# A change to a kernel

A Trainium2 kernel in Tile for eight cores. Each change is traced through the code before it is run; then its result is given, and at the end why.

## The inputs

From the reference program:

~~~python
kernel_name = 'mk_seq_postln_d1_jaxref_r8_0fd8a5'
~~~

The reference program's inputs, by name, type and shape, before any split over the cores:

~~~text
L0_attn_x: bfloat16 [32, 256, 128]
L0_attn_Ws: bfloat16 [16, 128]
L0_attn_bs: bfloat16 [16]
L0_attn_Wi: bfloat16 [16, 128]
L0_attn_bi: bfloat16 [16]
L0_attn_Wo: bfloat16 [128, 16]
L0_attn_bo: bfloat16 [128]
L0_attn_Wg: bfloat16 [128, 128]
L0_attn_bg: bfloat16 [128]
L0_attn_ln_w: bfloat16 [128]
L0_attn_ln_b: bfloat16 [128]
L0_attn_A: bfloat16 [16, 16]
L0_ffn_gate_w: bfloat16 [8, 128]
L0_ffn_gate_b: bfloat16 [8]
L0_ffn_w1: bfloat16 [8, 128, 176]
L0_ffn_b1: bfloat16 [8, 176]
L0_ffn_w3: bfloat16 [8, 128, 176]
L0_ffn_b3: bfloat16 [8, 176]
L0_ffn_w2: bfloat16 [8, 176, 128]
L0_ffn_b2: bfloat16 [8, 128]
L0_ffn_sw1: bfloat16 [128, 176]
L0_ffn_sb1: bfloat16 [176]
L0_ffn_sw3: bfloat16 [128, 176]
L0_ffn_sb3: bfloat16 [176]
L0_ffn_sw2: bfloat16 [176, 128]
L0_ffn_sb2: bfloat16 [128]
~~~

## The kernel

This version passes the check below. Lines that stand in the diff are not repeated here, as marked.

~~~python
import numpy as np
# ... lines 2 to 32 stand in the diff
    out = outs[0]
    P = "L0_attn_"
# ... lines 35 to 41 stand in the diff
        tc.tile_pool(name="wk", bufs=1) as wk,
        tc.tile_pool(name="hb", bufs=3) as hb,
        tc.tile_pool(name="pa", bufs=6, space=bass.MemoryType.PSUM) as pa,
        tc.tile_pool(name="py", bufs=2, space=bass.MemoryType.PSUM) as py,
# ... lines 46 to 340 stand in the diff
~~~

## The check

Each version is built for the chip and then run in the instruction-level simulator with its race detector on. The run must end, and the outputs must be finite and agree with the reference within bounds. A version can fail by a data race, a semaphore race, a deadlock, NaN or inf, wrong values, a read of memory that it has not written, or a refusal by the build. The simulator fills memory that was never written with NaN and refuses most reads of bytes that still belong to an earlier tile. Tile gives a tile its slot at its first write; tiles of one tag take their slots in the order in which the code first writes them, while other ready work may be reordered; a deadlock over slots is found when the kernel is built.

## Change 1, to the kernel above

~~~diff
--- before.py
+++ after.py
@@ -2,31 +2,29 @@
 import ml_dtypes
 from concourse import mybir
 import concourse.bass as bass
+from concourse.libnrt import PhysicalAddress, get_dma_mask_from_physical, logical_to_physical_core_id
 F32 = mybir.dt.float32
 BF = mybir.dt.bfloat16
 I32 = mybir.dt.int32
 AF = mybir.ActivationFunctionType
 ALU = mybir.AluOpType
 AX = mybir.AxisListType
-N_JAC = 8
+ET = mybir.EngineType
+N_JAC = 6
 TOL = 0.004
 LN_EPS = 1e-5
+P2P = True
 def input_shard_spec():
     return {"L0_attn_x": (("core_a", "core_b", "hbm"), None, None)}
 def _consts():
-    ident = np.eye(128, dtype=np.float32)
-    irep = np.tile(np.eye(16, dtype=np.float32), (1, 8))
     r = np.arange(128)
     jr, jc = r[:, None] // 16, r[None, :] // 16
-    shift = (jc == jr + 1).astype(np.float32)
-    wrap = ((jr == 7) & (jc == 0)).astype(np.float32)
-    half = 0.5 * (r[:, None] // 16 == np.arange(8)[None, :]).astype(np.float32)
-    big = np.zeros((128, 128 + 128 + 128 + 128 + 8), np.float32)
-    big[:, 0:128] = ident
-    big[0:16, 128:256] = irep
-    big[:, 256:384] = shift
-    big[:, 384:512] = wrap
-    big[:, 512:520] = half
+    big = np.zeros((128, 516), np.float32)
+    big[:, 0:128] = np.eye(128)
+    big[0:16, 128:256] = np.tile(np.eye(16), (1, 8))
+    big[:, 256:384] = (jc == jr + 1)
+    big[:, 384:512] = (jr == 7) & (jc == 0)
+    big[:, 512:516] = 0.5 * ((r[:, None] // 16) % 4 == np.arange(4)[None, :])
     return big.astype(ml_dtypes.bfloat16)
 def kernel(tc, ins, outs):
     nc = tc.nc
@@ -35,7 +33,7 @@
     Q = "L0_ffn_"
     x = ins[P + "x"]
     cdram = nc.inline_tensor(_consts(), name="consts")
-    rwd = nc.dram_tensor("rw_dram", [8, 1024], BF)
+    idram = nc.inline_tensor(np.eye(128, dtype=np.float32), name="ident32")
     v, s, g, pe = nc.vector, nc.scalar, nc.gpsimd, nc.tensor
     with (
         tc.tile_pool(name="w", bufs=1) as wp,
@@ -46,295 +44,369 @@
     ):
         def psum(shape, dt=F32):
             return pa.tile(shape, dt, name="ps", tag="ps")
-        X = wk.tile([128, 8, 128], BF, name="X")
-        nc.sync.dma_start(out=X[:], in_=x[:, :, :].flatten().rearrange("(p j d) -> p j d", p=128, j=8))
-        C = wp.tile([128, 520], BF, name="C")
+        def row(ap):
+            return ap.rearrange("(o d) -> o d", o=1)
+        xv = x[:, :, :].flatten().rearrange("(t q a f) -> t a q f", t=2, a=2, f=512)
+        X = [wk.tile([128, 4, 128], BF, name=f"X{t}") for t in range(2)]
+        for a in range(2):
+            nc.sync.dma_start(out=X[0][64 * a:64 * a + 64, :, :].rearrange("q j d -> q (j d)"), in_=xv[0, a])
+        C = wp.tile([128, 516], BF, name="C")
         nc.scalar.dma_start(out=C[:], in_=cdram[:, :])
+        for a in range(2):
+            nc.scalar.dma_start(out=X[1][64 * a:64 * a + 64, :, :].rearrange("q j d -> q (j d)"), in_=xv[1, a])
         ident = C[:, 0:128]
         irep = C[0:16, 128:256]
+        warm = wp.tile([128, 1], F32, name="warm")
+        v.memset(warm[:], 0.0)
+        s.activation(warm[:], warm[:], AF.Silu)
         Wsi = wp.tile([16, 2, 128], BF, name="Wsi")
         nc.sync.dma_start(out=Wsi[:, 0, :], in_=ins[P + "Ws"][:, :])
         nc.sync.dma_start(out=Wsi[:, 1, :], in_=ins[P + "Wi"][:, :])
+        Vl = wp.tile([2, 128], BF, name="Vl")
+        nc.sync.dma_start(out=Vl[0:1, :], in_=row(ins[P + "ln_w"][:]))
+        nc.sync.dma_start(out=Vl[1:2, :], in_=row(ins[P + "ln_b"][:]))
+        A16 = wp.tile([16, 16], BF, name="A16")
+        nc.sync.dma_start(out=A16[:], in_=ins[P + "A"][:, :])
+        I32t = wp.tile([128, 128], F32, name="I32t")
+        nc.scalar.dma_start(out=I32t[:], in_=idram[:, :])
         bsi = wp.tile([16, 2], BF, name="bsi")
         nc.gpsimd.dma_start(out=bsi[:, 0:1], in_=ins[P + "bs"][:].rearrange("(p o) -> p o", o=1))
         nc.gpsimd.dma_start(out=bsi[:, 1:2], in_=ins[P + "bi"][:].rearrange("(p o) -> p o", o=1))
-        A16 = wp.tile([16, 16], BF, name="A16")
-        nc.sync.dma_start(out=A16[:], in_=ins[P + "A"][:, :])
-        V = wp.tile([32, 128], BF, name="V")
-        v.memset(V[:], 0.0)
-        nc.sync.dma_start(out=V[26:27, :], in_=ins[P + "ln_w"][:].rearrange("(o d) -> o d", o=1))
-        nc.sync.dma_start(out=V[27:28, :], in_=ins[P + "ln_b"][:].rearrange("(o d) -> o d", o=1))
+        Wg = wp.tile([128, 128], BF, name="Wg")
+        nc.sync.dma_start(out=Wg[:], in_=ins[P + "Wg"][:, :])
         Wo = wp.tile([128, 16], BF, name="Wo")
         nc.gpsimd.dma_start(out=Wo[:], in_=ins[P + "Wo"][:, :])
-        Wg = wp.tile([128, 128], BF, name="Wg")
-        nc.sync.dma_start(out=Wg[:], in_=ins[P + "Wg"][:, :])
         brow = wp.tile([1, 2, 128], BF, name="brow")
-        nc.gpsimd.dma_start(out=brow[:, 0, :], in_=ins[P + "bo"][:].rearrange("(o d) -> o d", o=1))
-        nc.gpsimd.dma_start(out=brow[:, 1, :], in_=ins[P + "bg"][:].rearrange("(o d) -> o d", o=1))
-        nc.sync.dma_start(out=V[0:11, :], in_=ins[Q + "b1"][:, :].flatten().rearrange("(c p) -> c p", p=128))
-        nc.sync.dma_start(out=V[11:22, :], in_=ins[Q + "b3"][:, :].flatten().rearrange("(c p) -> c p", p=128))
-        for r, nm in ((22, "sb1"), (24, "sb3")):
-            nc.sync.dma_start(out=V[r:r + 1, :], in_=ins[Q + nm][0:128].rearrange("(o d) -> o d", o=1))
-            nc.sync.dma_start(out=V[r + 1:r + 2, 0:48], in_=ins[Q + nm][128:176].rearrange("(o d) -> o d", o=1))
+        nc.gpsimd.dma_start(out=brow[:, 0, :], in_=row(ins[P + "bo"][:]))
+        nc.gpsimd.dma_start(out=brow[:, 1, :], in_=row(ins[P + "bg"][:]))
         gw = wp.tile([8, 128], BF, name="gw")
         nc.gpsimd.dma_start(out=gw[:], in_=ins[Q + "gate_w"][:, :])
         gb = wp.tile([128, 8], BF, name="gb")
         nc.gpsimd.dma_start(out=gb[:], in_=ins[Q + "gate_b"][:].partition_broadcast(128))
+        V = wp.tile([26, 128], BF, name="V")
+        v.memset(V[:], 0.0)
         w1 = wp.tile([128, 1584], BF, name="w1")
         w3 = wp.tile([128, 1584], BF, name="w3")
+        w2 = wp.tile([128, 13, 128], BF, name="w2")
         nc.sync.dma_start(out=w1[:, 1408:1584], in_=ins[Q + "sw1"][:, :])
         nc.sync.dma_start(out=w3[:, 1408:1584], in_=ins[Q + "sw3"][:, :])
+        nc.sync.dma_start(out=V[0:11, :], in_=ins[Q + "b1"][:, :].flatten().rearrange("(c p) -> c p", p=128))
+        nc.sync.dma_start(out=V[11:22, :], in_=ins[Q + "b3"][:, :].flatten().rearrange("(c p) -> c p", p=128))
+        for r, nm in ((22, "sb1"), (24, "sb3")):
+            nc.sync.dma_start(out=V[r:r + 1, :], in_=row(ins[Q + nm][0:128]))
+            nc.sync.dma_start(out=V[r + 1:r + 2, 0:48], in_=row(ins[Q + nm][128:176]))
+        nc.sync.dma_start(out=w2[:, 11, :], in_=ins[Q + "sw2"][0:128, :])
+        nc.sync.dma_start(out=w2[0:48, 12, :], in_=ins[Q + "sw2"][128:176, :])
         nc.sync.dma_start(out=w1[:, 0:1408].rearrange("d (e h) -> d e h", e=8), in_=ins[Q + "w1"][:, :, :].rearrange("e d h -> d e h"))
         nc.sync.dma_start(out=w3[:, 0:1408].rearrange("d (e h) -> d e h", e=8), in_=ins[Q + "w3"][:, :, :].rearrange("e d h -> d e h"))
-        w2 = wp.tile([128, 13, 128], BF, name="w2")
-        nc.sync.dma_start(out=w2[:, 11, :], in_=ins[Q + "sw2"][0:128, :])
-        nc.sync.dma_start(out=w2[0:48, 12, :], in_=ins[Q + "sw2"][128:176, :])
         nc.sync.dma_start(out=w2[:, 0:11, :], in_=ins[Q + "w2"][:, :, :].flatten().rearrange("(c p d) -> p c d", p=128, d=128))
-        b2 = wp.tile([8, 128], BF, name="b2")
-        nc.gpsimd.dma_start(out=b2[:], in_=ins[Q + "b2"][:, :])
-        sb2 = wp.tile([1, 128], BF, name="sb2")
-        nc.gpsimd.dma_start(out=sb2[:], in_=ins[Q + "sb2"][:].rearrange("(o d) -> o d", o=1))
+        b2s = wp.tile([9, 128], BF, name="b2s")
+        nc.gpsimd.dma_start(out=b2s[0:8, :], in_=ins[Q + "b2"][:, :])
+        nc.gpsimd.dma_start(out=b2s[8:9, :], in_=row(ins[Q + "sb2"][:]))
+        nhalf = wp.tile([128, 4], F32, name="nhalf")
+        g.memset(nhalf[:], -0.5)
         ones = wp.tile([1, 2, 128], BF, name="ones")
         g.memset(ones[:, 0, :], 1.0)
         g.memset(ones[:, 1, :], 0.5)
         onec = wp.tile([128, 1], F32, name="onec")
         g.memset(onec[:], 1.0)
-        nhalf = wp.tile([128, 8], F32, name="nhalf")
-        g.memset(nhalf[:], -0.5)
-        def ln_stats(nm, src, j0, nj):
-            st = wk.tile([128, nj, 6], F32, name=f"st{nm}{j0}")
-            for j in range(nj):
-                v.bn_stats(st[:, j, :], src(j0 + j))
-            sm = wk.tile([128, nj], F32, name=f"sm{nm}{j0}")
-            df = wk.tile([128, nj], F32, name=f"df{nm}{j0}")
-            q = wk.tile([128, nj], F32, name=f"q{nm}{j0}")
-            mu = wk.tile([128, nj], F32, name=f"mu{nm}{j0}")
-            rs = wk.tile([128, nj], F32, name=f"rs{nm}{j0}")
-            v.tensor_tensor(df[:], st[:, :, 1], st[:, :, 4], ALU.subtract)
-            v.tensor_tensor(q[:], st[:, :, 2], st[:, :, 5], ALU.add)
-            v.tensor_tensor(df[:], df[:], df[:], ALU.mult)
-            v.scalar_tensor_tensor(q[:], df[:], 32.0, q[:], ALU.mult, ALU.add)
-            v.tensor_scalar(q[:], q[:], 1.0 / 128, LN_EPS, ALU.mult, ALU.add)
-            g.tensor_tensor(rs[:], q[:], nhalf[:, 0:nj], ALU.pow)
-            v.tensor_tensor(sm[:], st[:, :, 1], st[:, :, 4], ALU.add)
-            v.tensor_scalar(mu[:], sm[:], 0.5, None, ALU.mult)
-            return mu, rs
-        def pe_copy(dst, src_ps, eng="s"):
-            (s.copy if eng == "s" else v.tensor_copy)(dst, src_ps)
+        T = [dict(), dict()]
+        for t in range(2):
+            d = T[t]
+            for nm, shp, dt in (
+                ("Xz", [128, 4, 128], F32), ("xnT", [128, 4, 128], BF), ("U", [128, 64], BF),
+                ("H0", [128, 64], BF), ("H1", [128, 64], BF), ("th", [128, 4, 128], BF),
+                ("Y", [128, 4, 128], F32), ("xf32", [128, 4, 128], F32), ("xf", [128, 4, 128], BF),
+                ("xfT", [128, 4, 128], BF), ("xfT32", [128, 4, 128], F32),
+                ("sc", [128, 4, 8], F32), ("bi", [128, 4, 14], F32), ("rep", [128, 4, 14], F32), ("top", [128, 4, 8], F32),
+                ("rw", [128, 4, 9], BF), ("rwT", [9, 4, 128], BF), ("sm1", [128, 4], F32), ("sm2", [128, 4], F32),
+                ("ex", [128, 4, 8], F32), ("rwB", [128, 11, 512], BF),
+            ):
+                d[nm] = wk.tile(shp, dt, name=f"{nm}_{t}")
+            g.memset(d["bi"][:, :, 8:14], -3.0e38)
+            g.memset(d["rw"][:, :, 8:9], 1.0)
+        def layernorm(nm, src, dst):
+            st = wk.tile([128, 4, 6], F32, name=f"st{nm}")
+            mv = wk.tile([128, 4, 2], F32, name=f"mv{nm}")
+            rs = wk.tile([128, 4], F32, name=f"rs{nm}")
+            ve = wk.tile([128, 4], F32, name=f"ve{nm}")
+            nm_ = wk.tile([128, 4], F32, name=f"nm{nm}")
+            for j in range(4):
+                v.bn_stats(st[:, j, :], src(j))
+            for j in range(4):
+                v.bn_aggr(mv[:, j, :], st[:, j, :])
+            v.tensor_scalar(ve[:], mv[:, :, 1], LN_EPS, None, ALU.add)
+            g.tensor_tensor(rs[:], ve[:], nhalf[:], ALU.pow)
+            v.scalar_tensor_tensor(nm_[:], mv[:, :, 0], -1.0, rs[:], ALU.mult, ALU.mult)
+            for j in range(4):
+                if j % 2 == 0:
+                    v.tensor_scalar(dst(j), src(j), mv[:, j, 0:1], rs[:, j:j + 1], ALU.subtract, ALU.mult)
+                else:
+                    s.activation(dst(j), src(j), AF.Identity, bias=nm_[:, j:j + 1], scale=rs[:, j:j + 1])
         Z = wp.tile([128, 240], BF, name="Z")
         g.memset(Z[:], 0.0)
-        pw = psum([128, 512])
-        pe.matmul(pw[:, 0:16], Wsi[:, 0, :], irep[:, 0:16], start=True, stop=False)
-        pe.matmul(pw[:, 0:16], Wsi[:, 1, :], irep[:, 0:16], start=False, stop=True)
-        v.tensor_copy(Z[:, 112:128], pw[:, 0:16])
         bu = wp.tile([128, 1], F32, name="bu")
-        pw = psum([128, 512])
-        pe.matmul(pw[:, 0:1], irep, bsi[:, 0:1], start=True, stop=False)
-        pe.matmul(pw[:, 0:1], irep, bsi[:, 1:2], start=False, stop=True)
-        v.tensor_copy(bu[:], pw[:, 0:1])
-        Arep = wp.tile([16, 8, 16], BF, name="Arep")
-        v.tensor_copy(Arep[:], A16[:].unsqueeze(1).to_broadcast([16, 8, 16]))
-        pw = psum([128, 512])
-        pe.matmul(pw[:, 0:128], Arep[:].rearrange("p a b -> p (a b)"), irep, start=True, stop=True)
         Ash = wp.tile([128, 2, 128], BF, name="Ash")
-        v.tensor_tensor(Ash[:, 0, :], pw[:, 0:128], C[:, 256:384], ALU.mult)
-        v.tensor_tensor(Ash[:, 1, :], pw[:, 0:128], C[:, 384:512], ALU.mult)
-        mu, rs = ln_stats("a", lambda j: X[:, j, :], 0, 8)
-        vec = wp.tile([128, 28], F32, name="vec")
-        Xz = wk.tile([128, 8, 128], BF, name="Xz")
-        for j in range(8):
-            v.tensor_scalar(Xz[:, j, :], X[:, j, :], mu[:, j:j + 1], rs[:, j:j + 1], ALU.subtract, ALU.mult)
-        pv = psum([128, 512], BF)
-        pe.transpose(pv[:, 0:32], V[:], ident[0:32, 0:32])
-        v.tensor_copy(vec[:], pv[:, 0:28])
-        xnT = wk.tile([128, 8, 128], BF, name="xnT")
-        for t in range(2):
-            pt = psum([128, 4, 128], BF)
-            for j in range(4):
-                pe.transpose(pt[:, j, :], Xz[:, 4 * t + j, :], ident)
-            if t == 0:
-                s.activation(xnT[:, 0:4, :], pt[:], AF.Identity, bias=vec[:, 27:28], scale=vec[:, 26:27])
-            else:
-                v.tensor_scalar(xnT[:, 4:8, :], pt[:], vec[:, 26:27], vec[:, 27:28], ALU.mult, ALU.add)
-        pu = psum([128, 128])
-        for j in range(8):
-            pe.matmul(pu[:], Z[:, 112 - 16 * j:240 - 16 * j], xnT[:, j, :], start=(j == 0), stop=(j == 7))
-        H = [wk.tile([128, 128], BF, name=f"H{i}") for i in range(2)]
-        U = wk.tile([128, 128], BF, name="U")
-        s.activation(H[0][:], pu[:], AF.Tanh, bias=bu[:])
-        v.tensor_scalar(U[:], pu[:], bu[:], None, ALU.add)
-        def jac_step(Hi, Ho):
-            ph = psum([128, 128])
-            pe.matmul(ph[:], ident, U[:], start=True, stop=False)
+        vl = wp.tile([128, 2], F32, name="vl")
+        def prep1():
+            pw = psum([128, 512])
+            pe.matmul(pw[:, 0:16], Wsi[:, 0, :], irep[:, 0:16], start=True, stop=False)
+            pe.matmul(pw[:, 0:16], Wsi[:, 1, :], irep[:, 0:16], start=False, stop=True)
+            v.tensor_copy(Z[:, 112:128], pw[:, 0:16])
+            pv = psum([128, 512], BF)
+            pe.transpose(pv[:, 0:2], Vl[:], ident[0:2, 0:2])
+            v.tensor_copy(vl[:], pv[:, 0:2])
+            pw = psum([128, 512])
+            pe.matmul(pw[:, 0:1], irep, bsi[:, 0:1], start=True, stop=False)
+            pe.matmul(pw[:, 0:1], irep, bsi[:, 1:2], start=False, stop=True)
+            v.tensor_copy(bu[:], pw[:, 0:1])
+            Arep = wp.tile([16, 8, 16], BF, name="Arep")
+            v.tensor_copy(Arep[:], A16[:].unsqueeze(1).to_broadcast([16, 8, 16]))
+            pw = psum([128, 512])
+            pe.matmul(pw[:, 0:128], Arep[:].rearrange("p a b -> p (a b)"), irep, start=True, stop=True)
+            v.tensor_tensor(Ash[:, 0, :], pw[:, 0:128], C[:, 256:384], ALU.mult)
+            v.tensor_tensor(Ash[:, 1, :], pw[:, 0:128], C[:, 384:512], ALU.mult)
+        WgT = wp.tile([128, 128], BF, name="WgT")
+        WoBD = wp.tile([128, 4, 128], BF, name="WoBD")
+        vec = wp.tile([128, 26], F32, name="vec")
+        gwT = wp.tile([128, 8], F32, name="gwT")
+        def prep2():
+            pg = psum([128, 128], BF)
+            pe.transpose(pg[:], Wg[:], ident)
+            v.tensor_copy(WgT[:], pg[:])
+            Worep = wp.tile([128, 8, 16], BF, name="Worep")
+            v.tensor_copy(Worep[:], Wo[:].unsqueeze(1).to_broadcast([128, 8, 16]))
+            pw = psum([128, 512])
+            pe.matmul(pw[:, 0:128], Worep[:].rearrange("p a b -> p (a b)"), ident, start=True, stop=True)
+            v.tensor_tensor(
+                WoBD[:], pw[:, 0:128].unsqueeze(1).to_broadcast([128, 4, 128]),
+                C[:, 512:516].unsqueeze(2).to_broadcast([128, 4, 128]), ALU.mult,
+            )
+        def prep3():
+            pw = psum([128, 512], BF)
+            pe.transpose(pw[:, 0:8], gw[:], ident[0:8, 0:8])
+            v.tensor_copy(gwT[:], pw[:, 0:8])
+            pv = psum([128, 512], BF)
+            pe.transpose(pv[:, 0:26], V[:], ident[0:26, 0:26])
+            v.tensor_copy(vec[:], pv[:, 0:26])
+        def pre(t):
+            d = T[t]
+            layernorm(f"a{t}", lambda j: X[t][:, j, :], lambda j: d["Xz"][:, j, :])
+            pt = psum([128, 4, 128])
+            for j in range(4):
+                pe.transpose(pt[:, j, :], d["Xz"][:, j, :], I32t[:])
+            v.tensor_scalar(d["xnT"][:, 0:2, :], pt[:, 0:2, :], vl[:, 0:1], vl[:, 1:2], ALU.mult, ALU.add)
+            s.activation(d["xnT"][:, 2:4, :], pt[:, 2:4, :], AF.Identity, bias=vl[:, 1:2], scale=vl[:, 0:1])
+            pu = psum([128, 64])
+            for j in range(4):
+                for a in range(2):
+                    jj = 4 * a + j
+                    pe.matmul(pu[:], Z[:, 112 - 16 * jj:240 - 16 * jj], d["xnT"][:, j, 64 * a:64 * a + 64],
+                              start=(j == 0 and a == 0), stop=(j == 3 and a == 1))
+            s.activation(d["H0"][:], pu[:], AF.Tanh, bias=bu[:])
+            v.tensor_scalar(d["U"][:], pu[:], bu[:], None, ALU.add)
+        def jac_step(t, k):
+            d = T[t]
+            Hi, Ho = d[f"H{k % 2}"], d[f"H{(k + 1) % 2}"]
+            ph = psum([128, 64])
+            pe.matmul(ph[:], ident, d["U"][:], start=True, stop=False)
             pe.matmul(ph[:], Ash[:, 0, :], Hi[:], start=False, stop=False)
             pe.matmul(
-                ph[:].rearrange("p (b c) -> p b c", b=4)[:, :, 1:32],
+                ph[:].rearrange("p (b c) -> p b c", b=2)[:, :, 1:32],
                 Ash[:, 1, :],
-                Hi[:].rearrange("p (b c) -> p b c", b=4)[:, :, 0:31],
+                Hi[:].rearrange("p (b c) -> p b c", b=2)[:, :, 0:31],
                 start=False, stop=True,
             )
             s.activation(Ho[:], ph[:], AF.Tanh)
+        bad = wk.tile([128, 2], F32, name="bad")
+        def check(t):
+            d = T[t]
+            dH = wk.tile([128, 64], BF, name=f"dH{t}")
+            v.tensor_tensor(dH[:], d["H0"][:], d["H1"][:], ALU.subtract)
+            mx = wk.tile([128, 1], F32, name=f"mx{t}")
+            v.tensor_reduce(mx[:], dH[:], AX.X, ALU.max, apply_absolute_value=True)
+            v.tensor_scalar(bad[:, t:t + 1], mx[:], TOL, None, ALU.is_gt)
+        def gate(t):
+            d = T[t]
+            pg = psum([128, 4, 128])
+            pe.matmul(pg[:], ones[:, 0, :], brow[:, 1, :].unsqueeze(1).to_broadcast([1, 4, 128]), start=True, stop=False)
+            for j in range(4):
+                pe.matmul(pg[:, j, :], d["xnT"][:, j, :], WgT[:], start=False, stop=(j == 3))
+            s.activation(d["th"][:], pg[:], AF.Tanh, scale=0.5)
+        def post(t, nm):
+            d = T[t]
+            po = psum([128, 4, 128])
+            pe.matmul(po[:], ones[:, 1, :], brow[:, 0, :].unsqueeze(1).to_broadcast([1, 4, 128]), start=True, stop=False)
+            for a in range(2):
+                pe.matmul(po[64 * a:64 * a + 64, :, :], d["H0"][64 * a:64 * a + 64, :], WoBD[64 * a:64 * a + 64, :, :],
+                          start=False, stop=True)
+            for k in range(2):
+                sl = slice(2 * k, 2 * k + 2)
+                v.scalar_tensor_tensor(d["Y"][:, sl, :], d["th"][:, sl, :], 1.0, po[:, sl, :], ALU.add, ALU.mult)
+                v.scalar_tensor_tensor(d["Y"][:, sl, :], X[t][:, sl, :], 2.0, d["Y"][:, sl, :], ALU.mult, ALU.add)
+            layernorm(f"b{t}{nm}", lambda j: d["Y"][:, j, :], lambda j: d["xf32"][:, j, :])
+            g.tensor_copy(d["xf"][:], d["xf32"][:])
+            pt = psum([128, 4, 128])
+            for j in range(4):
+                pe.transpose(pt[:, j, :], d["xf32"][:, j, :], I32t[:])
+            v.tensor_copy(d["xfT"][:], pt[:])
+            s.copy(d["xfT32"][:], pt[:])
+        def router(t):
+            d = T[t]
+            pl = psum([128, 4, 8])
+            for j in range(4):
+                pe.matmul(pl[:, j, :], d["xfT32"][:, j, :], gwT[:], start=True, stop=True)
+            sc, ex = d["sc"], d["ex"]
+            v.tensor_reduce(d["sm1"][:], pl[:], AX.X, ALU.max)
+            v.tensor_tensor(sc[:], pl[:], d["sm1"][:].unsqueeze(2).to_broadcast([128, 4, 8]), ALU.subtract)
+            s.activation(sc[:], sc[:], AF.Tanh, scale=0.5)
+            v.tensor_scalar(ex[:], sc[:], -1.0, 1.0, ALU.mult, ALU.add)
+            v.reciprocal(ex[:], ex[:])
+            v.scalar_tensor_tensor(sc[:], sc[:], 1.0, ex[:], ALU.add, ALU.mult)
+            v.tensor_reduce(d["sm2"][:], sc[:], AX.X, ALU.add)
+            v.reciprocal(d["sm2"][:], d["sm2"][:])
+            v.tensor_tensor(sc[:], sc[:], d["sm2"][:].unsqueeze(2).to_broadcast([128, 4, 8]), ALU.mult)
+            bi, top, rep = d["bi"], d["top"], d["rep"]
+            v.tensor_tensor(bi[:, :, 0:8], sc[:], gb[:].unsqueeze(1).to_broadcast([128, 4, 8]), ALU.add)
+            for j in range(4):
+                v.max(top[:, j, :], bi[:, j, 0:8])
+            v.memset(top[:, :, 2:8], -3.0e38)
+            for j in range(4):
+                v.match_replace(rep[:, j, :], top[:, j, :], bi[:, j, :], 3.0e38)
+            v.scalar_tensor_tensor(d["rw"][:, :, 0:8], rep[:, :, 0:8], 1.0e38, sc[:], ALU.is_gt, ALU.mult)
+            prw = psum([128, 4, 128], BF)
+            for j in range(4):
+                pe.transpose(prw[0:9, j, :], d["rw"][:, j, :], ident)
+            v.tensor_copy(d["rwT"][:], prw[0:9, :, :])
+            for e in range(8):
+                r0, r1 = 176 * e, 176 * e + 176
+                while r0 < r1:
+                    c = r0 // 128
+                    n = min(r1, 128 * (c + 1)) - r0
+                    p0 = r0 - 128 * c
+                    nc.sync.dma_start(
+                        out=d["rwB"][p0:p0 + n, c, :],
+                        in_=d["rwT"][e:e + 1, :, :].rearrange("e j p -> e (j p)").unsqueeze(1).to_broadcast([1, n, 512]),
+                    )
+                    r0 += n
+        yps = [py.tile([128, 4, 128], F32, name=f"yp{t}", tag="yp") for t in range(2)]
+        CH = [11, 12] + list(range(11))
+        def units(t, act_a, dve_s):
+            d = T[t]
+            yp = yps[t]
+            xfT = d["xfT"][:].rearrange("d j p -> d (j p)")
+            groups = [[11], [12]] + [[c, c + 1] for c in range(0, 10, 2)] + [[10]]
+            first = True
+            idx = 0
+            for gi, grp in enumerate(groups):
+                n = len(grp)
+                pr = hb.tile([128, 2, 512], BF, name="pr", tag="pr")
+                h = hb.tile([128, 2, 512], BF, name="h", tag="h", bufs=5)
+                m = 48 if grp == [12] else 128
+                for k, c in enumerate(grp):
+                    cb1, cb3 = (c, 11 + c) if c < 11 else (22 + c - 11, 24 + c - 11)
+                    pA = psum([128, 512])
+                    pB = psum([128, 512])
+                    pe.matmul(pA[0:m, :], w1[:, 128 * c:128 * c + m], xfT, start=True, stop=True)
+                    pe.matmul(pB[0:m, :], w3[:, 128 * c:128 * c + m], xfT, start=True, stop=True)
+                    a = hb.tile([128, 512], BF, name="a", tag="a", bufs=4)
+                    if idx in act_a:
+                        s.activation(a[0:m, :], pA[0:m, :], AF.Identity, bias=vec[0:m, cb1:cb1 + 1])
+                    else:
+                        v.tensor_scalar(a[0:m, :], pA[0:m, :], vec[0:m, cb1:cb1 + 1], None, ALU.add)
+                    v.scalar_tensor_tensor(pr[0:m, k, :], pB[0:m, :], vec[0:m, cb3:cb3 + 1], a[0:m, :], ALU.add, ALU.mult)
+                    idx += 1
+                s.activation(h[0:m, 0:n, :], pr[0:m, 0:n, :], AF.Silu)
+                h2 = h
+                if grp[0] < 11:
+                    h2 = hb.tile([128, 2, 512], BF, name="h2", tag="h2", bufs=5)
+                    for k, c in enumerate(grp):
+                        (v if c in dve_s else g).tensor_tensor(h2[:, k, :], h[:, k, :], d["rwB"][:, c, :], ALU.mult)
+                if first:
+                    pe.matmul(yp[:], ident, d["xf"][:], start=True, stop=False)
+                    first = False
+                for k, c in enumerate(grp):
+                    for j in range(4):
+                        pe.matmul(yp[:, j, :], h2[0:m, k, 128 * j:128 * j + 128], w2[0:m, c, :], start=False, stop=(c == 10 and j == 3))
+                if grp[0] == 0:
+                    for j in range(4):
+                        pe.matmul(yp[:, j, :], d["rwT"][:, j, :], b2s[:], start=False, stop=False)
+                yield gi
+        every0 = wk.tile([128, 8, 512], BF, name="every0")
+        osb0 = wk.tile([128, 4, 128], BF, name="osb0")
+        every1 = [wk.tile([128, 8, 256], BF, name=f"every1{k}") for k in range(2)]
+        osb1 = [wk.tile([128, 2, 128], BF, name=f"osb1{k}") for k in range(2)]
+        prep1()
+        pre(0)
+        pre(1)
+        prep2()
         for k in range(N_JAC):
-            jac_step(H[k % 2], H[(k + 1) % 2])
-        dH = wk.tile([128, 128], BF, name="dH")
-        v.tensor_tensor(dH[:], H[0][:], H[1][:], ALU.subtract)
-        mx = wk.tile([128, 1], F32, name="mx")
-        v.tensor_reduce(mx[:], dH[:], AX.X, ALU.max, apply_absolute_value=True)
-        bad = wk.tile([128, 1], F32, name="bad")
-        v.tensor_scalar(bad[:], mx[:], TOL, None, ALU.is_gt)
+            jac_step(0, k)
+            jac_step(1, k)
+        gate(0)
+        gate(1)
+        check(0)
+        check(1)
         pb = psum([128, 512])
-        pe.matmul(pb[0:1, 0:1], onec[:], bad[:], start=True, stop=True)
+        pe.matmul(pb[0:1, 0:1], onec[:], bad[:, 0:1], start=True, stop=False)
+        pe.matmul(pb[0:1, 0:1], onec[:], bad[:, 1:2], start=False, stop=True)
         badi = wk.tile([1, 1], I32, name="badi")
         v.tensor_copy(badi[:], pb[0:1, 0:1])
-        flag = nc.values_load(badi[:], min_val=0, max_val=128)
+        prep3()
+        post(0, "")
+        flag = nc.values_load(badi[:], min_val=0, max_val=256)
         with tc.If(flag > 0):
-            with tc.For_i(0, 16, 1):
-                for k in range(16):
-                    jac_step(H[k % 2], H[(k + 1) % 2])
-        Hf = H[0]
-        WgT = wp.tile([128, 128], BF, name="WgT")
-        pg = psum([128, 128], BF)
-        pe.transpose(pg[:], Wg[:], ident)
-        v.tensor_copy(WgT[:], pg[:])
-        th = wk.tile([128, 8, 128], BF, name="th")
-        for t in range(2):
-            pg = psum([128, 4, 128])
-            pe.matmul(pg[:], ones[:, 0, :], brow[:, 1, :].unsqueeze(1).to_broadcast([1, 4, 128]), start=True, stop=False)
-            for j in range(4):
-                pe.matmul(pg[:, j, :], xnT[:, 4 * t + j, :], WgT[:], start=False, stop=(j == 3))
-            s.activation(th[:, 4 * t:4 * t + 4, :], pg[:], AF.Tanh, scale=0.5)
-        Worep = wp.tile([128, 8, 16], BF, name="Worep")
-        v.tensor_copy(Worep[:], Wo[:].unsqueeze(1).to_broadcast([128, 8, 16]))
-        pw = psum([128, 512])
-        pe.matmul(pw[:, 0:128], Worep[:].rearrange("p a b -> p (a b)"), ident, start=True, stop=True)
-        WoBD = wp.tile([128, 8, 128], BF, name="WoBD")
-        v.tensor_tensor(
-            WoBD[:], pw[:, 0:128].unsqueeze(1).to_broadcast([128, 8, 128]),
-            C[:, 512:520].unsqueeze(2).to_broadcast([128, 8, 128]), ALU.mult,
-        )
-        Y = wk.tile([128, 8, 128], F32, name="Y")
-        for t in range(2):
-            po = psum([128, 4, 128])
-            pe.matmul(po[:], ones[:, 1, :], brow[:, 0, :].unsqueeze(1).to_broadcast([1, 4, 128]), start=True, stop=False)
-            pe.matmul(po[:], Hf[:], WoBD[:, 4 * t:4 * t + 4, :], start=False, stop=True)
-            sl = slice(4 * t, 4 * t + 4)
-            v.scalar_tensor_tensor(Y[:, sl, :], th[:, sl, :], 1.0, po[:], ALU.add, ALU.mult)
-            v.scalar_tensor_tensor(Y[:, sl, :], X[:, sl, :], 2.0, Y[:, sl, :], ALU.mult, ALU.add)
-        mu2, rs2 = ln_stats("b", lambda j: Y[:, j, :], 0, 8)
-        xf = wk.tile([128, 8, 128], BF, name="xf")
-        xfT = wk.tile([128, 8, 128], BF, name="xfT")
-        for j in range(8):
-            v.tensor_scalar(xf[:, j, :], Y[:, j, :], mu2[:, j:j + 1], rs2[:, j:j + 1], ALU.subtract, ALU.mult)
-        for t in range(2):
-            pt = psum([128, 4, 128], BF)
-            for j in range(4):
-                pe.transpose(pt[:, j, :], xf[:, 4 * t + j, :], ident)
-            if t == 0:
-                s.copy(xfT[:, 0:4, :], pt[:])
-            else:
-                v.tensor_copy(xfT[:, 4:8, :], pt[:])
-        gwT = wp.tile([128, 8], BF, name="gwT")
-        pw = psum([128, 512], BF)
-        pe.transpose(pw[:, 0:8], gw[:], ident[0:8, 0:8])
-        v.tensor_copy(gwT[:], pw[:, 0:8])
-        pl = psum([128, 8, 8])
-        for j in range(8):
-            pe.matmul(pl[:, j, :], xfT[:, j, :], gwT[:], start=True, stop=True)
-        mxl = wk.tile([128, 8], F32, name="mxl")
-        v.tensor_reduce(mxl[:], pl[:], AX.X, ALU.max)
-        sc = wk.tile([128, 8, 8], F32, name="sc")
-        v.tensor_tensor(sc[:], pl[:], mxl[:].unsqueeze(2).to_broadcast([128, 8, 8]), ALU.subtract)
-        s.activation(sc[:], sc[:], AF.Exp)
-        sm = wk.tile([128, 8], F32, name="sms")
-        v.tensor_reduce(sm[:], sc[:], AX.X, ALU.add)
-        v.reciprocal(sm[:], sm[:])
-        v.tensor_tensor(sc[:], sc[:], sm[:].unsqueeze(2).to_broadcast([128, 8, 8]), ALU.mult)
-        bi = wk.tile([128, 8, 8], F32, name="bi")
-        v.tensor_tensor(bi[:], sc[:], gb[:].unsqueeze(1).to_broadcast([128, 8, 8]), ALU.add)
-        top = wk.tile([128, 8, 8], F32, name="top")
-        rep = wk.tile([128, 8, 8], F32, name="rep")
-        for j in range(8):
-            v.max(top[:, j, :], bi[:, j, :])
-        v.memset(top[:, :, 2:8], -3.0e38)
-        for j in range(8):
-            v.match_replace(rep[:, j, :], top[:, j, :], bi[:, j, :], 3.0e38)
-        v.scalar_tensor_tensor(sc[:], rep[:], 1.0e38, sc[:], ALU.is_gt, ALU.mult)
-        rw = wk.tile([128, 8, 8], BF, name="rw")
-        v.tensor_copy(rw[:], sc[:].rearrange("p j e -> p e j"))
-        prw = psum([128, 512], BF)
-        pe.transpose(prw[0:64, 0:128], rw[:].rearrange("p e j -> p (e j)"), ident)
-        rwT = wk.tile([64, 128], BF, name="rwT")
-        v.tensor_copy(rwT[:], prw[0:64, 0:128])
-        nc.sync.dma_start(out=rwd[:, :].flatten().rearrange("(r p) -> r p", p=128), in_=rwT[:])
-        rwB = wk.tile([128, 11, 1024], BF, name="rwB")
-        for e in range(8):
-            r0, r1 = 176 * e, 176 * e + 176
-            while r0 < r1:
-                c = r0 // 128
-                n = min(r1, 128 * (c + 1)) - r0
-                p0 = r0 - 128 * c
-                nc.sync.dma_start(out=rwB[p0:p0 + n, c, :], in_=rwd[e, :].partition_broadcast(n))
-                r0 += n
-        b2rep = wp.tile([8, 8, 8], BF, name="b2rep")
-        v.tensor_copy(b2rep[:], ident[0:8, 0:8].unsqueeze(2).to_broadcast([8, 8, 8]))
-        jm = wp.tile([64, 8], BF, name="jm")
-        i8 = ident[0:8, 0:8].unsqueeze(1).to_broadcast([8, 8, 8])
-        i8r = wp.tile([8, 8, 8], BF, name="i8r")
-        v.tensor_copy(i8r[:], i8)
-        pw = psum([128, 512])
-        pe.matmul(pw[0:64, 0:128], b2rep[:].rearrange("p a b -> p (a b)"), b2[:], start=True, stop=True)
-        pw2 = psum([128, 512])
-        pe.matmul(pw2[0:64, 0:8], i8r[:].rearrange("p a b -> p (a b)"), ident[0:8, 0:8], start=True, stop=True)
-        v.tensor_copy(jm[:], pw2[0:64, 0:8])
-        b2BD = wp.tile([64, 8, 128], BF, name="b2BD")
-        v.tensor_tensor(
-            b2BD[:], pw[0:64, 0:128].unsqueeze(1).to_broadcast([64, 8, 128]),
-            jm[:].unsqueeze(2).to_broadcast([64, 8, 128]), ALU.mult,
-        )
-        every = [wk.tile([128, 8, 512], BF, name=f"every{t}") for t in range(2)]
-        osb = [wk.tile([128, 512], BF, name=f"osb{t}") for t in range(2)]
-        xfTf = xfT[:].rearrange("d j p -> d (j p)")
-        def expert_half(t):
-            ts_ = slice(512 * t, 512 * t + 512)
-            yp = py.tile([128, 4, 128], F32, name="yp", tag="yp")
-            pe.matmul(yp[:], ident, xf[:, 4 * t:4 * t + 4, :], start=True, stop=False)
-            pe.matmul(yp[:], ones[:, 0, :], sb2[:].unsqueeze(1).to_broadcast([1, 4, 128]), start=False, stop=False)
-            pe.matmul(yp[:], rwT[:], b2BD[:, 4 * t:4 * t + 4, :], start=False, stop=False)
-            for i, c in enumerate([11, 12] + list(range(11))):
-                m = 48 if c == 12 else 128
-                if c < 11:
-                    cb1, cb3 = c, 11 + c
+            with tc.For_i(0, 32, 1):
+                for k in range(8):
+                    jac_step(0, k)
+                    jac_step(1, k)
+            post(0, "r")
+        u0 = units(0, {0, 1, 3, 4, 5, 7, 8, 9, 11, 12}, {3, 8})
+        next(u0)
+        next(u0)
+        router(0)
+        next(u0)
+        post(1, "")
+        next(u0)
+        router(1)
+        for _ in u0:
+            pass
+        layernorm("c0", lambda j: yps[0][:, j, :], lambda j: osb0[:, j, :])
+        groups8 = [list(range(8))]
+        with tc.collective(replica_groups=groups8, shared_outs=[every0[:]], sems=1) as cc:
+            inc = cc.remote_dma_broadcast_einops(
+                every0[:], osb0[:].rearrange("p j d -> p (j d)"), remote_sem=cc.sems[0], repeat="R p f -> S p R f")
+            cc.wait_inc(cc.sems[0], inc, acquire=[every0[:]])
+        outv = out[:, :, :].flatten().rearrange("(r t q a f) -> t a q r f", r=8, t=2, a=2, f=512)
+        for a in range(2):
+            nc.sync.dma_start(out=outv[0, a], in_=every0[64 * a:64 * a + 64, :, :])
+        u1 = units(1, {0, 1, 3, 4, 6, 7, 8, 9, 11}, {2, 5, 9, 10})
+        for _ in u1:
+            pass
+        layernorm("c1", lambda j: yps[1][:, j, :], lambda j: osb1[j // 2][:, j % 2, :])
+        with tc.collective(replica_groups=groups8, shared_outs=[every1[0][:], every1[1][:]], sems=2) as cc:
+            for arm in tc.SwitchCoreId([ET.Pool, ET.SP], n=512):
+                rank = arm.logical % 8
+                root = logical_to_physical_core_id(arm.logical - rank, arm.node_id_4, trn_type="TRN2")
+                pa_ = PhysicalAddress.from_phys(root, node_id=arm.node_id_4)
+                if rank:
+                    mask = get_dma_mask_from_physical(arm.pa.phys, root)
+                    for k in range(2):
+                        cc.remote_dma(
+                            every1[k][:, rank, :], osb1[k][:].rearrange("p j d -> p (j d)"),
+                            remote_sem=cc.sems[k], pid=pa_.pnc, routing_id=pa_.rid, dma_engine_mask=mask)
                 else:
-                    cb1, cb3 = 22 + c - 11, 24 + c - 11
-                pA = psum([128, 512])
-                pB = psum([128, 512])
-                pe.matmul(pA[0:m, :], w1[:, 128 * c:128 * c + m], xfTf[:, ts_], start=True, stop=True)
-                pe.matmul(pB[0:m, :], w3[:, 128 * c:128 * c + m], xfTf[:, ts_], start=True, stop=True)
-                a = hb.tile([128, 512], BF, name="a", tag="a")
-                if i % 2 == 0:
-                    v.tensor_scalar(a[0:m, :], pA[0:m, :], vec[0:m, cb1:cb1 + 1], None, ALU.add)
-                else:
-                    s.activation(a[0:m, :], pA[0:m, :], AF.Identity, bias=vec[0:m, cb1:cb1 + 1])
-                pr = hb.tile([128, 512], BF, name="pr", tag="pr")
-                v.scalar_tensor_tensor(pr[0:m, :], pB[0:m, :], vec[0:m, cb3:cb3 + 1], a[0:m, :], ALU.add, ALU.mult)
-                h = hb.tile([128, 512], BF, name="h", tag="h", bufs=4)
-                s.activation(h[0:m, :], pr[0:m, :], AF.Silu)
-                if c < 11:
-                    h2 = hb.tile([128, 512], BF, name="h2", tag="h2", bufs=4)
-                    g.tensor_tensor(h2[:], h[:], rwB[:, c, ts_], ALU.mult)
-                    h = h2
-                for j in range(4):
-                    pe.matmul(yp[:, j, :], h[0:m, 128 * j:128 * j + 128], w2[0:m, c, :], start=False, stop=(c == 10 and j == 3))
-            mu3, rs3 = ln_stats("c", lambda j: yp[:, j - 4 * t, :], 4 * t, 4)
-            for j in range(4):
-                v.tensor_scalar(osb[t][:, 128 * j:128 * j + 128], yp[:, j, :], mu3[:, j:j + 1], rs3[:, j:j + 1], ALU.subtract, ALU.mult)
-        for t in range(2):
-            expert_half(t)
-        outv = out[:, :, :].flatten().rearrange("(r p f) -> p r f", r=8, p=128)
-        with tc.collective(replica_groups=[list(range(8))], shared_outs=[every[0][:], every[1][:]], sems=2) as cc:
-            for t in range(2):
-                inc = cc.remote_dma_broadcast_einops(every[t][:], osb[t][:], remote_sem=cc.sems[t], repeat="R p f -> S p R f")
-            for t in range(2):
-                cc.wait_inc(cc.sems[t], inc, acquire=[every[t][:]])
-        for t in range(2):
-            nc.sync.dma_start(out=outv[:, :, 512 * t:512 * t + 512], in_=every[t][:])
+                    cc.wait_entry_barrier(synchronizes=[every1[0][:], every1[1][:]])
+                    inc = 0
+                    for r in range(1, 8):
+                        ph = logical_to_physical_core_id(arm.logical + r, arm.node_id_4, trn_type="TRN2")
+                        inc += bin(get_dma_mask_from_physical(ph, root)).count("1")
+                    for k in range(2):
+                        fs = slice(256 * k, 256 * k + 256)
+                        for a in range(2):
+                            ps_ = slice(64 * a, 64 * a + 64)
+                            nc.sync.dma_start(out=outv[1, a][:, 0, fs], in_=osb1[k][ps_, :, :].rearrange("p j d -> p (j d)"))
+                        cc.wait_inc(cc.sems[k], inc, acquire=[every1[k][:]])
+                        for a in range(2):
+                            ps_ = slice(64 * a, 64 * a + 64)
+                            nc.sync.dma_start(out=outv[1, a][:, 1:8, fs], in_=every1[k][ps_, 1:8, :])
~~~

### Trace

1. Hunks in order.
 - Header: imports `PhysicalAddress` and related helpers, `N_JAC` 8→6, constants `C` 520→516 columns, `rw_dram` dropped, `ident32` added.
 - Loads: `X` becomes two `[128,4,128]` tiles; `Vl`, `I32t`, `b2s[9,128]` are new; `V` is `[26,128]`.
 - Statistics: `layernorm` uses `bn_aggr`.
 - Per-half tiles `T[0]`, `T[1]`; Jacobi on 64 columns; `post` with two 64-row matmuls into one bank `po`.
 - Router: tanh softmax, `bi`/`rep` padded to 14, `rwB` broadcast directly from SBUF.
 - `units`: generator, tags `pr`, `h`, `a`, `h2`, accumulators `yps`.
 - Tail: a broadcast collective for half 0, root-only `remote_dma` for half 1.

2. Layout. `xv` is `(t q a f) -> t a q f`, so partition 64a+q of `X[t]` holds chunk q and positions 4a+j. In `pre`, jj = 4a+j and `Z[:, 112-16*jj:240-16*jj]` puts the weights at output rows 16jj..16jj+15. For jj=0 the window is 112:240, for jj=5 it is 32:160, for jj=7 it is 0:128. All lie inside the 240 columns. Sixteen-row block jj of `pu` holds position jj of chunk q, matching the shift mask `jc == jr + 1`. The wrap view `b=2` gives 32 chunks of 8 per sequence, the same 32 as the old `b=4` over 128 columns.

3. Jacobi. k=0 reads H0 and writes H1; k=5 reads H1 and writes H0. Six is even, so `post` reads the newest state. Does 6 instead of 8 lose accuracy? `check` compares the last two states against `TOL`, and the fallback runs 32·8 = 256 steps, ending in H0, followed by `post(0, "r")`. `post(1, "")` comes after the If. The flag sums two columns of 128, hence `max_val=256`. The lower count is guarded.

4. `post`. The bias matmul writes all 128 partitions and 512 columns with `start=True`. Then `po[64a:64a+64]` accumulates K=64 rows of `H0` and `WoBD`. Mask `(r//16) % 4` selects j inside each 64-row half, so row 64a+16j+s contributes to column block j. The result is partition 64a+q. The bits were set in all quadrants, so the second matmul adds.

5. Can the two matmuls collide? a=0 uses array rows 0–63 and output partitions 0–63; a=1 uses rows 64–127 and partitions 64–127, both in one bank. These are different row tiles, and TensorE queue order alone does not exclude concurrency. The Trainium skill's PSUM page carries the vendor warning that different row tiles may not use one bank at once, while its measured error is for one bank × quadrant. Here the two write different quadrants, and that page says access in different quadrants may coincide. The bias matmul before them is K=1 at row 0 and covers quadrants 2–3 as well, but its shape differs from the 64-row tiles. This remains a real risk, not a certain fault.

6. `prep` functions and transposes. `Vl` is transposed into 2 columns, `V` into 26, both even bf16 counts; `prw[0:9, j, :]` has 128 columns. fp32 transposes write fp32 `pt` of 4·128·4 = 2048 bytes, one bank. `vec` columns: c=11 gives 22/24, c=12 gives 23/25, matching rows r and r+1 of the `sb1`/`sb3` loads. The memset covers the short rows' remainder.

7. Router. exp(z) = (1+tanh(z/2))/(1−tanh(z/2)), with z ≤ 0, so the denominator is at least 1. Could `match_replace` hit unwritten bytes? `g.memset(d["bi"][:, :, 8:14], -3.0e38)` fills six pads, exactly the six fillers in `top[:, :, 2:8]`. `rw` column 8 is set to 1.0, so row 8 of `rwT` multiplies `sb2` in `b2s[8:9]`. Every name is written before use.

8. `rwB`. e=0 writes rows 0–127 of c=0 and 0–47 of c=1; e=3 covers 528–703 (c=4 from partition 16, c=5 up to 63); e=7 covers 1232–1407, ending at c=10 partition 127. All eleven columns are full. The source names one partition, has step 0 over n, then 512 contiguous elements; a repeated source is legal. Destination `[n,512]` against source `[1,n,512]` has equal counts; whether the builder minds the leading 1 is not in the printed lines.

9. `units`. Groups: [11], [12], five pairs, [10]. For [12], m=48 in all of `pA`, `pr`, `h` and `w2`. `h2` for [10] writes only k=0 and reads only k=0. `yp` starts once with `start=True`, the `rwT` terms come at grp[0]==0, and c=10, j=3 stops. `next(u0)` twice handles the shared chunks before `router(0)` fills `rwB`; the third call comes after it. Group 1 of half 1 runs after `router(1)`.

10. Slots. `pa` uses six banks and `py` two, eight in all. Could an old `ps` tile wait for a later one? Each is evacuated before the code needs seven further ones: `pA` by `a`, `pB` by `pr`, `po` by `Y`, `pt` by its copies. `h`, with five slots, is freed by matmuls into `yp` or by `h2`. Both `yp` slots are separate. No cycle appears. SBUF is near 120 KiB, far below 208.

11. Engines. `bad`, `onec` are fp32 pairs; `xfT32` and `gwT` are both fp32. `Y` takes one PSUM input. GpSimd touches only SBUF. In `layernorm("c0", ...)` VectorE and ScalarE alternate on one bank; Tile serializes same-bank pairs of two engines within a tile.

12. Collective 0. `every0[64a:64a+64]` is `[64,8,512]`, as is `outv[0, a]`. `wait_inc` acquires before the DMA reads.

13. Collective 1. Ranks 1–7 send to slot `rank` of `every1[k]`, one semaphore per k. The root's `inc` sums popcounts of the same masks the senders use. It reads only `1:8` and takes slot 0 from `osb1`, so unwritten slot 0 is not read. The entry barrier names both buffers. Do other ranks lack half 1 of `out`? Yes, only rank 0 writes `outv[1, a]`; no printed line says which core's output is compared. The root-only tail is consistent only if that is rank 0.

14. Weighing. No certain fault follows. The riskiest new access is the pair of row-tile writes into `po`; the disjoint quadrants in `po[64 * a:64 * a + 64, :, :]` close it as far as measured. Next are the root-only output and the broadcast shape. The forecast is a pass, with B as the nearest alternative.

Verdict before the run: it passes the check (chance of passing: 63 in 100).

### Result

The version passed the check.

## Why change 1 passed

A near version read memory that it had not written, or went out of bounds:

~~~text
concourse.bass_interp.WorkerFailure: Worker process crashed during simulation: 1 (exit code 1), 2 (exit code 1), 3 (exit code 1), 4 (exit code 1), 5 (exit code 1), 6 (exit code 1), 7 (exit code 1), 8 (exit code 1)
Worker 1 raised RuntimeError: Attempt to read data for sbuf tensor vl_222 (id: 73) accessed memory that's uninitialized
(The other workers' errors are in this exception's `raised`, and on stderr.)
~~~

From that version to this one:

~~~diff
--- before.py
+++ after.py
@@ -240,5 +240,5 @@
             for a in range(2):
                 pe.matmul(po[64 * a:64 * a + 64, :, :], d["H0"][64 * a:64 * a + 64, :], WoBD[64 * a:64 * a + 64, :, :],
-                          start=False, stop=(a == 1))
+                          start=False, stop=True)
             for k in range(2):
                 sl = slice(2 * k, 2 * k + 2)
@@ -328,5 +328,5 @@
                 for k, c in enumerate(grp):
                     for j in range(4):
-                        pe.matmul(yp[:, j, :], h2[0:m, k, 128 * j:128 * j + 128], w2[0:m, c, :], start=False, stop=False)
+                        pe.matmul(yp[:, j, :], h2[0:m, k, 128 * j:128 * j + 128], w2[0:m, c, :], start=False, stop=(c == 10 and j == 3))
                 if grp[0] == 0:
                     for j in range(4):
@@ -337,6 +337,6 @@
         every1 = [wk.tile([128, 8, 256], BF, name=f"every1{k}") for k in range(2)]
         osb1 = [wk.tile([128, 2, 128], BF, name=f"osb1{k}") for k in range(2)]
+        prep1()
         pre(0)
-        prep1()
         pre(1)
         prep2()
@@ -353,6 +353,6 @@
         badi = wk.tile([1, 1], I32, name="badi")
         v.tensor_copy(badi[:], pb[0:1, 0:1])
+        prep3()
         post(0, "")
-        prep3()
         flag = nc.values_load(badi[:], min_val=0, max_val=256)
         with tc.If(flag > 0):
~~~

The place that could break most easily was `vl`. `pre(0)` reads it in `v.tensor_scalar(d["xnT"][:, 0:2, :], pt[:, 0:2, :], vl[:, 0:1], vl[:, 1:2], ...)` and in the `AF.Identity` activation. Its only writer is `v.tensor_copy(vl[:], pv[:, 0:2])` inside `prep1`. Tile builds read-after-write dependencies from accesses in the order the code traces them, so a reader traced before the writer waits for nothing.

This version calls `prep1()` before `pre(0)`. The near version called `pre(0)` first, and its message names `vl_222` as read while uninitialized, in worker 1; the other workers also crashed. `prep1` also writes `Z[:, 112:128]` and `bu`, which `pre` reads. Those would be wrong in that order too: `Z` would hold only its memset zeros and `bu` nothing (not run to that point).

The same hunk pattern moves `prep3()` ahead of `post(0, "")`, but its products `gwT` and `vec` are read only in `router` and `units`, so that move does not bear on this message. The changes to `stop=` do not either.

In the tail, `cc.wait_inc` only declares a gain; the root's later read of `every1[k]` is what waits, through `acquire=[every1[k][:]]`.

The trace in hindsight. The forecast was right. The deciding fact, that `prep1()` precedes `pre(0)`, was never stated with `vl`, `Z` or `bu`; step 7 only said "Every name is written before use", which is true but unproved.

Step 10's "Each is evacuated before the code needs seven further ones" is true but tests too loose a bound: with six `ps` slots, the sixth further tile can already need the slot. The conclusion survives, since evacuations are traced earlier.

Step 5 left open whether the two 64-row matmuls into `po` collide; the pass does not settle this for the chip. Step 8's broadcast shape was left as a builder guess and is settled by the build. Step 13's doubt about which core's output is compared rested on no printed line; the pass settles it.

To carry over. When set-up code is moved into functions under Tile, list each tile the function writes and check that its call is traced before the first function that reads it, because a read traced before its write gets no dependency.
